# A change to a kernel

A Trainium2 kernel in raw Bass. Each change is traced through the code before it is run; then its result is given, and at the end why.

## The inputs

From the reference program:

~~~python
kernel_name = 'mk_prb_d1_jaxref_r8_d39e0a'
_drawn_inputs = setup_inputs
def setup_inputs(seed: int=0):
    np.random.seed(seed)
    _w = jnp.asarray
    def _L0_attn_setup():
        import jax, jax.numpy as jnp
        import numpy as np
        NUM_BUCKETS = 63
        def _rp_bucket(N):
            rel = jnp.arange(N)[None, :] - jnp.arange(N)[:, None]
            half = NUM_BUCKETS // 2
            return (jnp.clip(rel, -half, half) + half).astype(jnp.int32)
        key = jax.random.key(seed)
        ks = jax.random.split(key, 7)
        B, N, C, H = (4, 128, 128, 16)
        hd = C // H
        g = lambda k, shp, sc: jax.random.normal(k, shp, jnp.float32) * sc
        return {'x': g(ks[0], (B, N, C), 1.0), 'w_qkv': g(ks[1], (3 * C, C), C ** (-0.5)), 'w_proj': g(ks[2], (C, C), C ** (-0.5)), 'b_proj': jnp.zeros((C,), jnp.float32), 'rpe_q_table': g(ks[3], (H, hd, NUM_BUCKETS), 0.02), 'rpe_k_table': g(ks[4], (H, hd, NUM_BUCKETS), 0.02), 'rpe_v_table': g(ks[5], (H, NUM_BUCKETS, hd), 0.02)}
    _L0_attn_in = _L0_attn_setup()
    def _L0_ffn_setup():
        import jax, jax.numpy as jnp
        import numpy as np
        E = 64
        K = 6
        CAP = 64
        ROUTE_SCALE = 1.0
        key = jax.random.key(seed)
        ks = jax.random.split(key, 9)
        B, S, D, I = (2, 128, 128, 88)
        SI = 2 * I
        s = 0.02
        return {'x': jax.random.normal(ks[0], (B, S, D), jnp.float32), 'gate_w': jax.random.normal(ks[1], (E, D), jnp.float32) * s, 'gate_b': jnp.zeros((E,), jnp.float32), 'w1': jax.random.normal(ks[2], (E, I, D), jnp.float32) * s, 'w2': jax.random.normal(ks[3], (E, D, I), jnp.float32) * s, 'w3': jax.random.normal(ks[4], (E, I, D), jnp.float32) * s, 'ws1': jax.random.normal(ks[5], (SI, D), jnp.float32) * s, 'ws2': jax.random.normal(ks[6], (D, SI), jnp.float32) * s, 'ws3': jax.random.normal(ks[7], (SI, D), jnp.float32) * s}
    _L0_ffn_in = _L0_ffn_setup()
    _d = {'L0_attn_x': _L0_attn_in['x'], 'L0_attn_w_qkv': _L0_attn_in['w_qkv'], 'L0_attn_w_proj': _L0_attn_in['w_proj'], 'L0_attn_b_proj': _L0_attn_in['b_proj'], 'L0_attn_rpe_q_table': _L0_attn_in['rpe_q_table'], 'L0_attn_rpe_k_table': _L0_attn_in['rpe_k_table'], 'L0_attn_rpe_v_table': _L0_attn_in['rpe_v_table'], 'L0_ffn_gate_w': _L0_ffn_in['gate_w'], 'L0_ffn_gate_b': _L0_ffn_in['gate_b'], 'L0_ffn_w1': _L0_ffn_in['w1'], 'L0_ffn_w2': _L0_ffn_in['w2'], 'L0_ffn_w3': _L0_ffn_in['w3'], 'L0_ffn_ws1': _L0_ffn_in['ws1'], 'L0_ffn_ws2': _L0_ffn_in['ws2'], 'L0_ffn_ws3': _L0_ffn_in['ws3']}
    _x0 = _d['L0_attn_x']
    _d['L0_attn_x'] = jax.random.normal(jax.random.fold_in(jax.random.key(seed), 1), (4, 1024, 128), dtype=_x0.dtype)
    del _x0
    return _d
def setup_inputs(seed=0):
    import zlib
    import numpy as np
    out = dict(_drawn_inputs(seed))
    spreads = {'L0_attn_b_proj': (0.0, 0.367), 'L0_ffn_gate_b': (0.0, 0.8)}
    factors = {'L0_attn_rpe_q_table': 39.96,
     'L0_attn_rpe_k_table': 64.0,
     'L0_attn_rpe_v_table': 16.493,
     'L0_ffn_gate_w': 8.0,
     'L0_ffn_w1': 8.0,
     'L0_ffn_w2': 8.0,
     'L0_ffn_w3': 8.0,
     'L0_ffn_ws1': 8.0,
     'L0_ffn_ws2': 8.0,
     'L0_ffn_ws3': 8.0}
    for name, (base, spread) in spreads.items():
        noise = np.random.default_rng([zlib.crc32(name.encode()), seed]).standard_normal(out[name].shape)
        drawn = base * np.exp(spread * noise) if base else spread * noise
        out[name] = jnp.asarray(drawn.astype(out[name].dtype))
    for name, factor in factors.items():
        out[name] = (out[name] * factor).astype(out[name].dtype)
    return out
~~~

## The kernel

This version passes the check below. Parts that the changes do not touch are left out, as marked.

~~~python
from contextlib import ExitStack
import concourse.bass as bass
from concourse import mybir
F32 = mybir.dt.float32
BF16 = mybir.dt.bfloat16
I32 = mybir.dt.int32
ALU = mybir.AluOpType
ACT = mybir.ActivationFunctionType
AX = mybir.AxisListType
P = 128
COMBOS = 6
K_PART = [0, 0, 1, 1, 0, 2]
Q_PART = [0, 1, 0, 1, 2, 0]
TILE = 32
# ... lines 15 to 19 left out
ROW_M = 64
ROW_L = 73
ROW_K = 73
ROWS = 79
FAR = ROWS - ROW_M
# ... lines 25 to 28 left out
BIG = 1.0e30
def wait(eng, sem, value):
    if not isinstance(value, int) or value > 0:
        eng.wait_ge(sem, value)
# ... lines 33 to 44 left out
def program(nc, x, wqkvg, w_proj, b_proj, rk_far, rq_far, rk_dist, rq_dist, rv_rows, rv_far,
            gate_b, w13, w2, ws1, ws3, ws2, ident_c, tri_c, kconst_c, vmask_c, slot_c, out):
    B, N, C = x.shape
    T = B * N
    NB = T // P
    G = T // 512
    H = 16
    HD = C // H
    HEADS = B * H
    NJ = N // P
    E = gate_b.shape[1]
    I = w13.shape[3]
# ... lines 57 to 59 left out
    TOPK, CAP = 6, 64
    hm = 30
    ctx = ExitStack()
    with ctx:
        def sb(name, shape, dt=F32):
            return ctx.enter_context(nc.sbuf_tensor(name, shape, dt))
        def sem(name):
            return ctx.enter_context(nc.semaphore(name))
        def dram(name, shape, dt=F32):
# ... lines 69 to 76 stand in the diff
        aj_d = dram("aj_d", [N, P])
        xb_d = dram("xb_d", [E * CAP, C])
        yb_d = dram("yb_d", [E * CAP, C])
        X = sb("X", [P, NB, C])
        XNA = sb("XNA", [P, NB, C])
        VR = sb("VR", [P, B, H, NJ, HD])
        ON = sb("ON", [P, NB, C])
        TV = sb("TV", [P, H, VARS, HD])
        PT = sb("PT", [P, TILE + NJ * N + TILE])
        accm = sb("accm", [P, 2, N])
        Qs = sb("Qs", [ROWS, 4, N], BF16)
        Ks = sb("Ks", [ROWS, 4, N], BF16)
# ... lines 89 to 91 left out
        dq_e = sb("dq_e", [P, N])
        dq_s = sb("dq_s", [P, N])
        aj_e = sb("aj_e", [P, NJ, P])
# ... lines 95 to 103 left out
        ident = sb("ident", [P, P])
# ... lines 105 to 108 left out
        idx = sb("idx", [P, NB, 8], I32)
        wts = sb("wts", [P, TOPK, NB])
# ... lines 111 to 116 stand in the diff
                n *= s
            w = n if dt == F32 else n // 2
            a = t[:, at:at + w]
            if dt != F32:
                a = a.bitcast(dt)
            names = " ".join("abcd"[:len(shape) - 1])
# ... lines 123 to 161 stand in the diff
        wq_s, at = cut(WTf, at, [P, 3 * C + E])
        ws1_s, at = cut(WTf, at, [P, 2 * I])
        ws3_s, at = cut(WTf, at, [P, 2 * I])
        ws2_s, at = cut(WTf, at, [P, 2, C])
        bp_s, at = cut(WTf, at, [P, C])
        cqk, at = cut(WTf, at, [P, 2, 2 * H])
        st6, at = cut(WTf, at, [P, NB, 6])
        mean, at = cut(WTf, at, [P, NB])
        rstd, at = cut(WTf, at, [P, NB])
        tmpn, at = cut(WTf, at, [P, 2, NB])
        assert at <= 3072
        ygf = yg[:, :, :].rearrange("p a b -> p (a b)")
        at = 0
        gb_s, at = cut(ygf, at, [P, E])
        slot_s, at = cut(ygf, at, [P, E])
        trib, at = cut(ygf, at, [P, P], BF16)
        oneb, at = cut(ygf, at, [P, P], BF16)
# ... lines 179 to 188 stand in the diff
        tprt, _ = cut(ew2[:, :], 0, [P, 3, 2, P], BF16)
        W13 = [t[:, 0:8 * I].rearrange("p (m w i) -> p m w i", w=2, i=I) for t in (ew, ygf)]
# ... lines 191 to 194 left out
        EG = [dq_e[0:I, 256 * p:256 * p + 256] for p in range(2)]
        EY = [aj_e[0:CAP, 4 * p:4 * p + 4, :] for p in range(2)]
# ... lines 197 to 209 stand in the diff
        sh_psum, sh_silu, sh_ready, z_psum, z_added = (
            sem("sh_psum"), sem("sh_silu"), sem("sh_ready"), sem("z_psum"), sem("z_added"))
        c_psum, cf_ready, cqk_scaled = sem("c_psum"), sem("cf_ready"), sem("cqk_scaled")
# ... lines 213 to 221 stand in the diff
            sem("s1_ready"), sem("s1_read"), sem("s2_ready"), sem("s2_read"))
        accT_psum, mparts_ready, mrow_psum, mrow_ready = (
            sem("accT_psum"), sem("mparts_ready"), sem("mrow_psum"), sem("mrow_ready"))
        dq_psum, dq_copied, dq_out, dq_in = sem("dq_psum"), sem("dq_copied"), sem("dq_out"), sem("dq_in")
        aj_psum, aj_copied, aj_out = sem("aj_psum"), sem("aj_copied"), sem("aj_out")
        win_in, toe_in, toe_out = [sem("win_in0"), sem("win_in1")], sem("toe_in"), sem("toe_out")
        y_psum, ym_ready = sem("y_psum"), sem("ym_ready")
# ... lines 229 to 247 left out
        def turns(eng, count, body):
            for g in range(2):
                body(g, g % 2, 0)
            with eng.Fori(1, count // 2 - 1) as k:
                for p in range(2):
# ... lines 253 to 258 stand in the diff
            early = G * (HEADS - H) // HEADS
            return {(HEADS, 10): range(0, early // 2), (HEADS + 1, 0): range(early // 2, early),
                    (None, None): range(early, G)}.get((h, s), ())
        def load_rows(eng, e, p, done=None):
            eng.dma_start(XB[p], xb_d[bass.ds(e * 4 * CAP, 4 * CAP), :].rearrange("(a p) c -> p a c", p=P)).then_inc(done or xb_in[p], 16)
        def load_w13(eng, e, p, done=None):
            eng.dma_start(W13[p].rearrange("p m w i -> p (m w i)"),
                          w13[:, bass.ds(e * 4, 4), :, :].rearrange("p m w i -> p (m w i)")).then_inc(done or ew_in[p], 16)
        def load_w2(eng, e, p, done=None):
            eng.dma_start(W2[p][0:I, :, :], w2[:, bass.ds(e * 4, 4), :]).then_inc(done or w2_in[p], 16)
        def batch_of(h):
            b = h // H
            return b if isinstance(h, int) else nc.s_assert_within(
# ... lines 272 to 281 stand in the diff
            def parts_out(dst, src, part, sem_):
                for n in range(0, COMBOS, 2):
# ... lines 284 to 287 left out
                    sp.dma_start(dst[:, n:n + 2, :], view).then_inc(sem_, 16)
# ... lines 289 to 308 left out
            sp.wait_ge(zero_set, 1)
            sp.wait_ge(tv_ready, 1)
            edge = (REACH - DIST) // 2
            for lo, n, src in ((0, edge, Z[0:edge, 0:C]), (edge, DIST, Ym[0:DIST, 0:C]), (edge + DIST, edge, Ym[0:edge, C:2 * C])):
                sp.dma_start(toe_d[:, lo:lo + n, :].rearrange("h m d -> m h d"),
# ... lines 314 to 332 stand in the diff
                parts_out(q_stack[:, :, tok], QP[p], Q_PART, stacks_out[p])
                sp.wait_ge(k_cut, g + 1)
# ... lines 335 to 351 stand in the diff
                b, hh = batch_of(h), h % H
# ... lines 353 to 362 stand in the diff
            def shear(s, J0, J1, t):
                return rows(t, (P * J0 + TILE * s) * P + TILE - 1,
# ... lines 365 to 372 left out
            def iteration(i, c, peeled):
# ... lines 374 to 380 left out
                if on(2):
                    sp.wait_ge(dq_out, 16 * (h + 3))
                    wait(sp, aj_psum, 2 * h + 4)
                    sp.dma_start(dq_s[:, :], rows(dq_d, 1, [[DROW + 1, P], [1, N]])).then_inc(dq_in, 16)
                if on(-1):
                    window_in(h - 1, 1)
# ... lines 387 to 392 stand in the diff
                        sp.wait_ge(wt_in[(c + 1) % 4], 64 * (i + (c + 1) // 4 + 1))
                    sp.dma_start(aj_d.rearrange("(a p) n -> p a n", p=P), aj_e[:, :, :]).then_inc(aj_out, 16)
# ... lines 395 to 432 left out
            for g in range(G):
                sp.wait_ge(pj_add, g + 1)
                sp.dma_start(ov[:, g * 4:g * 4 + 4, :], X[:, g * 4:g * 4 + 4, :]).then_inc(stored, 16)
            sp.wait_ge(stored, 16 * G)
        @block.gpsimd
# ... lines 438 to 446 stand in the diff
                pool.memset(Vst[:, J, :, :, :], 1.0)
            pool.memset(zcol[:, :], 0.0).then_inc(zcol_set, 1)
            pool.sem_inc(pads_set, 1)
            pool.wait_ge(zcol_set, 1)
# ... lines 451 to 479 stand in the diff
            load_w2(pool, 0, 0, turn0_in)
# ... lines 481 to 501 left out
        def _(pe):
            def mm(o, l, r, start=True, stop=True):
                return pe.matmul(o, l, r, start=start, stop=stop, skip_group_check=True)
            pe.sem_inc(fin_psum, 1)
            pe.wait_ge(tabs_in, 48)
            def transposes(g):
# ... lines 508 to 514 stand in the diff
                for q in range(4):
# ... lines 516 to 519 left out
            def group(g, p, k2):
                XTp = XT[:, p, :]
                pe.wait_ge(xt_ready, g + 1)
                wait(pe, cf_ready, g)
                mm(PS[:, 1, :], wq_s[:, 0:C], XTp).then_inc(qk_psum, 1)
                wait(pe, vg_copied, g)
                for q in range(4):
                    ins = mm(PS[:, 3 + q // 2, (q % 2) * 192:(q % 2) * 192 + 192], XT[:, p, q * P:(q + 1) * P],
                             wq_s[:, 2 * C:3 * C + E], start=q % 2 == 0)
                ins.then_inc(vg_psum, 1)
                if not isinstance(g, int) or g > 0:
                    shared_out(g - 1)
                mm(PS[:, 2, :], wq_s[:, C:2 * C], XTp).then_inc(qk_psum, 1)
                mm(PS[0:I, 5, :], ws1_s[:, 0:I], XTp)
                mm(PS[0:I, 6, :], ws3_s[:, 0:I], XTp).then_inc(sh_psum, 1)
                mm(PS[0:I, 7, :], ws1_s[:, I:2 * I], XTp)
                pe.wait_ge(kf_ready, g + 1)
                mm(PS[0:I, 2, :], ws3_s[:, I:2 * I], XTp).then_inc(sh_psum, 1)
                if after(g, G):
                    transposes(g + 1)
                pe.wait_ge(qf_ready, g + 1)
                mm(PS[0:32, 1, :], cqk[:, 0, :], QF)
                mm(PS[32:64, 1, :], cqk[:, 1, :], KF).then_inc(c_psum, 1)
            transposes(0)
            pe.wait_ge(w_in, 16 * 14)
            for v in range(2):
                mm(PS[:, 6, v * P:(v + 1) * P], vm_s[:, v * P:(v + 1) * P], rvf_s, start=v == 0)
            ins = mm(PS[:, 7, 0:C], rev_s[0:DIST, :], rvr_s)
# ... lines 548 to 563 stand in the diff
                    t = 4 * J + s
                    w = span(TILE * (t - 1), TILE * (t + 2), half)
# ... lines 566 to 637 left out
            def misc_free(h, *which):
                for s, v, *per in which:
                    most = HEADS
                    wait(pe, s, (per[0] if per else 1) * (v if not isinstance(v, int) else min(v, most)))
            def project(groups, heads):
# ... lines 643 to 650 left out
                for g in groups:
# ... lines 652 to 655 left out
                    for q in range(4):
                        ins = mm(PS[:, 2 + g % 2, q * P:(q + 1) * P], accm[:, g % 2, q * P:(q + 1) * P], wp[:, :], start=q == 0)
                    ins.then_inc(pj_y, 1)
# ... lines 659 to 665 stand in the diff
                        unit(i, c + 1, s, 0)
# ... lines 667 to 694 left out
                    if s in (5, 7) and on(2):
# ... lines 696 to 701 left out
                        for a in range(4):
                            J = 4 * part + a
# ... lines 704 to 706 left out
                        for a in range(4):
                            J = 4 * part + a
# ... lines 709 to 711 left out
                    if s == 13 and on(-1):
                        misc_free(h, (mrow_ready, h + 1), (on_ready, h - 1), (aj_copied, h + 3, 2), (dq_copied, h + 4))
                        pe.wait_ge(toe_in, 16 * h)
# ... lines 715 to 720 stand in the diff
                            ins = mm(PS[TILE * q:TILE * q + HD, 4 + (c - 1) % 2, 0:256], ysel[:, q, :], Ym[:, :], start=False)
# ... lines 722 to 768 left out
        def _(act):
# ... lines 770 to 775 left out
            def group(g, p, k2):
                act.wait_ge(qk_psum, 2 * g + 1)
                wait(act, stacks_out[p], STORES * k2)
                wait(act, q_cut, g)
                wait(act, c_psum, g)
                act.activation(QF, PS[:, 1, :], ACT.Copy, scale=SC)
                act.activation(QP[p][:, 0, :], PS[:, 1, :], ACT.Copy, scale=SC).then_inc(qf_ready, 1)
                act.wait_ge(qk_psum, 2 * g + 2)
                wait(act, k_cut, g)
                act.activation(KF, PS[:, 2, :], ACT.Copy)
                act.activation(KP[p][:, 0, :], PS[:, 2, :], ACT.Copy).then_inc(kf_ready, 1)
                wait(act, sh_ready, 2 * g)
                for a in range(2):
                    act.wait_ge(sh_psum, 2 * g + a + 1)
                    act.activation(EX[0:I, a, :], PS[0:I, 5 + 2 * a, :], ACT.Silu).then_inc(sh_silu, 1)
                if after(g, G):
                    columns(g + 1, 1 - p)
                act.wait_ge(c_psum, g + 1)
                wait(act, c_cut, g)
# ... lines 795 to 810 stand in the diff
                act.activation(PT[:, TILE + N * J + 512 * half:TILE + N * J + 512 * half + 512],
                               PS[:, 2 + u % 2, :], ACT.Exp).then_inc(s2_read, 1)
# ... lines 813 to 818 left out
            def iteration(i, c, peeled):
                h = 4 * i + c
                on = lambda n: (not peeled) or 0 <= c + n < HEADS
                for s in range(SLOTS):
# ... lines 823 to 834 left out
                    if s == 11 and on(3):
                        act.wait_ge(dq_psum, h + 4)
                        wait(act, dq_out, 16 * (h + 3))
                        act.activation(dq_e[:, :], MISC, ACT.Copy).then_inc(dq_copied, 1)
                    if s in (5, 7) and on(2):
                        part = (s - 5) // 2
                        act.wait_ge(ajk_psum, 2 * h + 5 + part)
                        wait(act, aj_out, 16 * (h + 2))
# ... lines 843 to 848 stand in the diff
                        exps(i, c - 1, s + SLOTS - LAG)
# ... lines 850 to 884 left out
        def _(dve):
            n = [0]
            def step(ins):
                n[0] += 1
                ins.then_inc(dve_step, 1)
                dve.wait_ge(dve_step, n[0])
            dve.wait_ge(x_in, 64)
            for k in range(NB):
                ins = dve.bn_stats(st6[:, k, :], X[:, k, :])
            ins.then_inc(bn_done, 1)
# ... lines 895 to 903 left out
            step(dve.tensor_scalar(rstd, rstd, 1e-5, None, ALU.add))
            dve.sem_inc(stats_ready, 1)
# ... lines 906 to 915 stand in the diff
            def shared_add(g):
# ... lines 917 to 923 stand in the diff
                    k[0] += 1
                    ins.then_inc(dve_step, 1)
                    dve.wait_ge(dve_step, g * PER + (base + k[0]))
                if after(g, G):
                    rows_of(g + 1)
                dve.wait_ge(xn_ready, g + 1)
# ... lines 930 to 945 left out
                ins.then_inc(vg_copied, 1)
                if not isinstance(g, int) or g > 0:
                    shared_add(g - 1)
# ... lines 949 to 954 stand in the diff
            step(dve.tensor_copy(mx[:, 0, 0:2], tres[:, :, LOW]))
            step(dve.tensor_tensor(tres[:, :, :], tres[:, :, :], mx[:, 0, 0:2].unsqueeze(2).broadcast_to([P, 2, P]), ALU.subtract))
# ... lines 957 to 972 left out
            hd = lambda a: a.rearrange("p (h d) -> p h d", h=H)
            dve.tensor_tensor(hd(Ym[:, C:2 * C]), TV[:, :, 1, :], TV[:, :, 0, :], ALU.subtract)
# ... lines 975 to 1038 stand in the diff
            def project(groups):
                dve.wait_ge(y_added, 5 * NB + 1)
                for g in groups:
# ... lines 1042 to 1057 stand in the diff
                    if on(1) and s >= 2:
                        dve.wait_ge(s1_ready, SLOTS * (h + 1) + s + 1)
                        dst = accm[:, (c + 1) % 2, 512 * (s % 2):512 * (s % 2) + 512]
                        dve.wait_ge(s1_read, SLOTS * (h + 1) + max(2, s - 1))
                        dve.tensor_tensor(dst, PS[:, s % 2, :], dst, ALU.max).then_inc(s1_read, 1)
# ... lines 1063 to 1081 left out
                    if s == 9 and on(-2):
                        hh = h - 2
# ... lines 1084 to 1087 left out
                        dst = ON[:, :, :].rearrange("p (b j) (h d) -> p b h j d", b=B, h=H)[
# ... lines 1089 to 1091 left out
                    if s in (5, 7) and on(2):
# ... lines 1093 to 1097 left out
                        dve.tensor_tensor(w, q6, w, ALU.add).then_inc(aj_copied, 1)
                    if s == 13 and on(-1):
                        dve.wait_ge(y_psum, h)
                        wait(dve, rel_done, h - 1)
                        dve.tensor_tensor(Ym[:, :].rearrange("p (t a x) -> p a t x", t=NJ, x=4),
# ... lines 1103 to 1114 stand in the diff
            def silu(e, p, k):
                dve.wait_ge(ex_silu, e + 1)
                wait(dve, ex_y, e - 1)
                dve.tensor_tensor(EG[p], PS[0:I, 2 + p, 256:512], EH[p], ALU.mult).then_inc(ex_g, 1)
# ... lines 1119 to 1122 left out
def kernel(**inputs):
# ... lines 1124 to 1127 left out
    H, HD, NBK = a["attn_rpe_q_table"].shape
    C = H * HD
    E, D = a["ffn_gate_w"].shape
    I = a["ffn_w1"].shape[1]
# ... lines 1132 to 1187 left out
~~~

## The check

Each version is built for the chip and then run in the instruction-level simulator with its race detector on. The run must end, and the outputs must be finite and agree with the reference within bounds. A version can fail by a data race, a semaphore race, a deadlock, NaN or inf, wrong values, a read of memory that it has not written, or a refusal by the build. The simulator fills memory that was never written with NaN and refuses most reads of bytes that still belong to an earlier tile. The race detector takes semaphore waits and drains, with what follows from them, as order. Queue order serves between TensorE's matmuls and transposes, except in the row-tile case below; on another engine it does not order a compute instruction's write after an earlier compute instruction's read, whatever the distance. It also counts as data races, when nothing orders them, two engines on one PSUM bank and 32-partition quadrant, reads included; two matmuls from different row tiles of one tiling mode into one bank and quadrant; and two Pool instructions in which different Q7 cores both read or both write the same 16 partitions, the cores being counted from each operand's start partition. A wait on an engine's compute instruction covers its earlier compute instructions. Most reads of SBUF or PSUM bytes last written under another tensor's name are refused, padding included.

## Change 1, to the kernel above

~~~diff
--- before.py
+++ after.py
@@ -69,8 +69,9 @@
             return nc.dram_tensor(name, shape, dt, kind="Internal").ap()
         q_stack = dram("q_stack", [H * HD, COMBOS, T], BF16)
         k_stack = dram("k_stack", [H * HD, COMBOS, T], BF16)
-        q_far = dram("q_far", [H, FAR, T], BF16)
-        k_far = dram("k_far", [H, FAR, T], BF16)
+        q_far = dram("q_far", [H, 6, T], BF16)
+        k_far = dram("k_far", [H, 6, T], BF16)
+        zero_d = dram("zero_d", [3, N], BF16)
         tab_stack = dram("tab_stack", [H * HD, COMBOS, 2, P], BF16)
         dq_d = dram("dq_d", [P, DROW])
         toe_d = dram("toe_d", [H, REACH, HD])
@@ -111,6 +112,7 @@
         ew = sb("ew", [P, 4 * 2 * I])
         ew2 = sb("ew2", [P, 4 * C])
         exb = sb("exb", [P, 2, C])
+        LG = sb("LG", [P, NB, E])
         def cut(t, at, shape, dt=F32):
             n = 1
             for s in shape[1:]:
@@ -123,39 +125,38 @@
             kw = {"abcd"[k]: shape[k + 1] for k in range(len(shape) - 1)}
             return (a.rearrange(f"p ({names}) -> p {names}", **kw) if len(shape) > 2 else a), at + w
         at = 0
-        LG, at = cut(PT, at, [P, NB, E])
-        RB, at = cut(PT, at, [P, NB, E])
-        RC, at = cut(PT, at, [P, NB, E])
-        RD, at = cut(PT, at, [P, NB, E])
         ONf = ON[:, :, :].rearrange("p a b -> p (a b)")
-        at = 0
-        RV66, at = cut(ONf, at, [P, NB, E + 2])
-        maskb, at = cut(ONf, at, [P, NB, E], BF16)
-        half_total, at = cut(ONf, at, [P, E], BF16)
+        QB = NB // 4
+        at = NB * C // 2
+        RB, at = cut(ONf, at, [P, QB, E])
+        RC, at = cut(ONf, at, [P, QB, E])
+        RD, at = cut(ONf, at, [P, QB, E])
+        maskb, at = cut(ONf, at, [P, QB, E], BF16)
+        prevb, at = cut(ONf, at, [P, QB, E], BF16)
         assert at <= NB * C
+        RV66, at = cut(ew, 0, [P, QB, E + 2])
         accf = accm[:, :, :].rearrange("p a b -> p (a b)")
-        prevb, at = cut(accf, 0, [P, NB, E], BF16)
         WPf = WP[:, :, :].rearrange("p a b -> p (a b)")
         TOEf = TOE[:, :, :].rearrange("p a b -> p (a b)")
-        XN, at = cut(accf, 0, [P, 4, C])
-        XT, at = cut(accf, at, [P, 2, 512])
+        XT, at = cut(accf, 0, [P, 2, 512])
         QF, at = cut(accf, at, [P, 512])
-        CF, QR = dq_e[:, 0:512], dq_e[:, 512:N]
+        CF, fz = cut(PT, 0, [P, 512])
+        QR, fz = cut(PT, fz, [P, 512])
         KR, CR = WPf[:, 0:512], WPf[:, 512:N]
-        QP = [cut(dq_s, 0, [P, 3, 512], BF16)[0]]
+        QP0, fz = cut(PT, fz, [P, 3, 512], BF16)
+        QP = [QP0]
         KP = [cut(TOEf, 0, [P, 3, 512], BF16)[0]]
         CP = [cut(TOEf, 768, [P, 3, 512], BF16)[0]]
-        fz = 0
-        QP1, fz = cut(ONf, fz, [P, 3, 512], BF16)
-        KP1, fz = cut(ONf, fz, [P, 3, 512], BF16)
-        CP1, fz = cut(ONf, fz, [P, 3, 512], BF16)
+        QP1, fz = cut(PT, fz, [P, 3, 512], BF16)
+        KP1, fz = cut(PT, fz, [P, 3, 512], BF16)
+        CP1, fz = cut(PT, fz, [P, 3, 512], BF16)
         QP.append(QP1)
         KP.append(KP1)
         CP.append(CP1)
-        KF, fz = cut(ONf, fz, [P, 512])
-        Z, fz = cut(ONf, fz, [P, 1024])
-        aje = aj_e[:, :, :].rearrange("p a b -> p (a b)")
-        EX, at = cut(aje, 0, [P, 2, 512])
+        KF, fz = cut(PT, fz, [P, 512])
+        EX, fz = cut(PT, fz, [P, 2, 512])
+        Z, fz = cut(PT, fz, [P, 1024])
+        assert fz <= TILE + NJ * N
         WTf = WT[:, :, :, :].rearrange("p a b c -> p (a b c)")
         at = 0
         HG, at = cut(WTf, at, [P, 2, 512])
@@ -179,10 +180,10 @@
         rmax, at = cut(ygf, at, [P, NB])
         rsum, at = cut(ygf, at, [P, NB])
         top8, at = cut(ygf, at, [P, NB, 8])
+        carry, at = cut(ygf, at, [P, E], BF16)
         assert at <= TOPK * C
         rvr_s = WPf[0:DIST, N:N + C]
         rev_s = WPf[:, N + C:N + 2 * C]
-        ones = ew[0:H, C:C + 512].bitcast(BF16)
         vm_s = WPf[0:2, N + 2 * C:N + 2 * C + 2 * P]
         rvf_s = ew[0:2, 0:C]
         tres = exb
@@ -197,13 +198,13 @@
         PS = ctx.enter_context(nc.psum_tensor("PS", [P, 8, 512], F32))
         MISC = PS[:, 6:8, :].rearrange("p a b -> p (a b)")
         w_in, x_in, c_in, tabs_in = sem("w_in"), sem("x_in"), sem("c_in"), sem("tabs_in")
-        zero_set, one_set, zeros_out, ones_out, zcol_set = (
-            sem("zero_set"), sem("one_set"), sem("zeros_out"), sem("ones_out"), sem("zcol_set"))
+        zero_set, one_set, zeros_out, xb_zeroed, zcol_set = (
+            sem("zero_set"), sem("one_set"), sem("zeros_out"), sem("xb_zeroed"), sem("zcol_set"))
         psum_zeroed, pads_set = sem("psum_zeroed"), sem("pads_set")
         dve_step, cut_step = sem("dve_step"), sem("cut_step")
         bn_done, max_step, rden_ready = sem("bn_done"), sem("max_step"), sem("rden_ready")
         stats_ready, rstd_ready = sem("stats_ready"), sem("rstd_ready")
-        xn_ready, xna_copied = sem("xn_ready"), sem("xna_copied")
+        xn_ready, c_half = sem("xn_ready"), sem("c_half")
         xt_psum, xt_ready, qk_psum, qf_ready, kf_ready = (
             sem("xt_psum"), sem("xt_ready"), sem("qk_psum"), sem("qf_ready"), sem("kf_ready"))
         vg_psum, vg_copied = sem("vg_psum"), sem("vg_copied")
@@ -213,9 +214,9 @@
         q_cut, k_cut, c_cut, stacks_out = sem("q_cut"), sem("k_cut"), sem("c_cut"), [sem("stacks_out0"), sem("stacks_out1")]
         tv_psum, tv_ready, tabs_cut, tabs_out = (
             sem("tv_psum"), sem("tv_ready"), sem("tabs_cut"), sem("tabs_out"))
-        route_max, route_exp, mask_ready, pos_psum, pos_read, idx_ready, wts_ready = (
+        route_max, route_exp, mask_ready, pos_psum, pos_read, idx_ready, pt_free = (
             sem("route_max"), sem("route_exp"), sem("mask_ready"), sem("pos_psum"), sem("pos_read"),
-            sem("idx_ready"), sem("wts_ready"))
+            sem("idx_ready"), sem("pt_free"))
         stack_in = [sem(f"stack_in{r}") for r in range(4)]
         wt_in = [sem(f"wt_in{r}") for r in range(4)]
         s1_ready, s1_read, s2_ready, s2_read = (
@@ -253,6 +254,9 @@
                     body(2 * k + p, p, k)
             for g in range(count - 2, count):
                 body(g, g % 2, g // 2)
+        def routing(h):
+            q, j = divmod(h + 3, 6)
+            return (q, j) if 0 <= q < 4 else (None, None)
         def after(g, count, n=1):
             return not isinstance(g, int) or g + n < count
         def projected(h, s):
@@ -272,10 +276,10 @@
                 b, 0, B - 1, skip_runtime_bounds_check_because="the loops' heads are below HEADS")
         def rows(t, offset, pattern):
             return bass.AP(t.tensor, offset, pattern)
-        STACKS = 16 * 5
+        STACKS = 16 * 7
         STORES = 16 * (3 + 3 + 4)
-        ONES = 16 * 5 * (T // 1024)
-        ZEROS = 16 * (2 + E * CAP // 1024 + 3 * (T // 1024))
+        ZEROS = 16 * 3
+        XB_ZEROS = 16 * (E * CAP // 1024)
         block = ctx.enter_context(nc.Block())
         @block.sync
         def _(sp):
@@ -314,19 +318,7 @@
                              src.rearrange("p (h d) -> p h d", h=H)).then_inc(toe_out, 16)
             sp.dma_start(dq_d[:, 0:N], Z[:, :]).then_inc(zeros_out, 16)
             sp.dma_start(dq_d[:, N:DROW], Z[:, 0:P]).then_inc(zeros_out, 16)
-            for n in range(E * CAP // 1024):
-                sp.dma_start(xb_d[n * 1024:(n + 1) * 1024, :].rearrange("(p a) n -> p (a n)", p=P),
-                             Z[:, :]).then_inc(zeros_out, 16)
-            Zb = Z[0:H, :].bitcast(BF16)
-            for n in range(3):
-                for m in range(T // 1024):
-                    sp.dma_start(q_far[:, n, m * 1024:(m + 1) * 1024], Zb[:, 0:1024]).then_inc(zeros_out, 16)
-            sp.wait_ge(one_set, 1)
-            one3 = ones.unsqueeze(1).broadcast_to([H, 3, 1024])
-            for m in range(T // 1024):
-                cols = slice(m * 1024, (m + 1) * 1024)
-                for dst, n in ((q_far, 6), (q_far, 12), (k_far, 0), (k_far, 3), (k_far, 9)):
-                    sp.dma_start(dst[:, n:n + 3, cols], one3).then_inc(ones_out, 16)
+            sp.dma_start(zero_d, Z[0:3, 0:N // 2].bitcast(BF16)).then_inc(zeros_out, 16)
             def stores(g, p, k2):
                 tok = bass.ds(g * 512, 512)
                 sp.wait_ge(q_cut, g + 1)
@@ -335,17 +327,16 @@
                 parts_out(k_stack[:, :, tok], KP[p], K_PART, stacks_out[p])
                 sp.wait_ge(c_cut, g + 1)
                 for m in range(2):
-                    sp.dma_start(q_far[:, 3 + 6 * m:6 + 6 * m, tok], CP[p][16 * m:16 * m + 16, :, :]).then_inc(stacks_out[p], 16)
-                    sp.dma_start(k_far[:, 6 + 6 * m:9 + 6 * m, tok], CP[p][32 + 16 * m:48 + 16 * m, :, :]).then_inc(stacks_out[p], 16)
-            turns(sp, G, stores)
+                    sp.dma_start(q_far[:, 3 * m:3 * m + 3, tok], CP[p][16 * m:16 * m + 16, :, :]).then_inc(stacks_out[p], 16)
+                    sp.dma_start(k_far[:, 3 * m:3 * m + 3, tok], CP[p][32 + 16 * m:48 + 16 * m, :, :]).then_inc(stacks_out[p], 16)
+            for g in range(G):
+                stores(g, g % 2, g // 2)
             sp.wait_ge(zeros_out, ZEROS)
             for p in range(2):
                 sp.wait_ge(stacks_out[p], STORES * (G // 2))
             sp.wait_ge(tabs_out, 96)
             sp.wait_ge(toe_out, 48)
             sp.wait_ge(pads_set, 1)
-            sp.wait_ge(ones_out, ONES)
-            sp.wait_ge(idx_ready, 1)
             sp.wait_ge(psum_zeroed, 1)
             def load_stacks(i, c):
                 h, r = (4 * i + c) % HEADS, c % 4
@@ -353,10 +344,13 @@
                 tok = bass.ds(b * N, N)
                 qs = q_stack.rearrange("(h d) n t -> h (d n) t", h=H)[bass.ds(hh, 1), :, tok].rearrange("a n t -> (a n) t")
                 sp.dma_start(Qs[0:48, r, :], qs).then_inc(stack_in[r], 16)
-                sp.dma_start(Qs[ROW_M:ROWS, r, :], q_far[bass.ds(hh, 1), :, tok].rearrange("a n t -> (a n) t")).then_inc(stack_in[r], 16)
+                sp.dma_start(Qs[ROW_M:ROW_M + 3, r, :], zero_d).then_inc(stack_in[r], 16)
+                sp.dma_start(Qs[ROW_M + 6:ROW_M + 12, r, :], q_far[bass.ds(hh, 1), :, tok].rearrange("a n t -> (a n) t")).then_inc(stack_in[r], 16)
                 ks = k_stack.rearrange("(h d) n t -> h (d n) t", h=H)[bass.ds(hh, 1), :, tok].rearrange("a n t -> (a n) t")
                 sp.dma_start(Ks[0:48, r, :], ks).then_inc(stack_in[r], 16)
-                sp.dma_start(Ks[ROW_M:ROWS, r, :], k_far[bass.ds(hh, 1), :, tok].rearrange("a n t -> (a n) t")).then_inc(stack_in[r], 16)
+                for m, row in ((0, ROW_M + 3), (1, ROW_M + 12)):
+                    sp.dma_start(Ks[row:row + 3, r, :],
+                                 k_far[bass.ds(hh, 1), 3 * m:3 * m + 3, tok].rearrange("a n t -> (a n) t")).then_inc(stack_in[r], 16)
                 sp.dma_start(tab[0:48, r, :, :],
                              tab_stack.rearrange("(h d) n v p -> h (d n) v p", h=H)[bass.ds(hh, 1), :, :, :].rearrange(
                                  "a n v p -> (a n) v p")).then_inc(stack_in[r], 16)
@@ -387,6 +381,10 @@
                 if on(3):
                     wait(sp, s2_ready, SLOTS * h)
                     load_stacks(i, c + 3)
+                if c == -3:
+                    for n in range(E * CAP // 1024):
+                        sp.dma_start(xb_d[n * 1024:(n + 1) * 1024, :].rearrange("(p a) n -> p (a n)", p=P),
+                                     Z[:, :]).then_inc(xb_zeroed, 16)
                 if on(2):
                     sp.wait_ge(aj_copied, 2 * h + 6)
                     if not peeled or c + 1 >= 0:
@@ -438,9 +436,9 @@
         def _(pool):
             pool.memset(Z, 0.0).then_inc(zero_set, 1)
             pool.dma_start(trib, tri_c).then_inc(c_in, 16)
-            pool.memset(ones, 1.0)
             pool.memset(oneb, 1.0).then_inc(one_set, 1)
-            pool.memset(Ks[:, :, :], 0.0)
+            pool.memset(Ks[0:ROW_M, :, :], 0.0)
+            pool.memset(Ks[ROW_M:ROWS, :, :], 1.0)
             pool.memset(Qs[:, :, :], 1.0)
             pool.memset(tab[:, :, :, :], 0.0)
             for J in range(2):
@@ -451,29 +449,29 @@
             zero_row = zcol[:, :].broadcast_to([P, 512])
             pool.wait_ge(c_in, 16)
             def group(g, p, k2):
-                pool.wait_ge(xn_ready, g + 1)
-                pool.tensor_copy(XNA[:, bass.ds(g * 4, 4), :], XN).then_inc(xna_copied, 1)
-                for m, (F, R, Pt, rdy, done, np_) in enumerate(
-                        ((KF, KR, KP[p], kf_ready, k_cut, P), (CF, CR, CP[p], cf_ready, c_cut, 64))):
-                    def gstep(ins, k):
-                        ins.then_inc(cut_step, 1)
-                        pool.wait_ge(cut_step, g * 6 + (3 * m + k))
-                    pool.wait_ge(rdy, g + 1)
-                    gstep(pool.tensor_tensor(R[0:np_, :], F[0:np_, :], Pt[0:np_, 0, :], ALU.subtract), 1)
-                    gstep(pool.tensor_tensor(Pt[0:np_, 1, :], R[0:np_, :], zero_row[0:np_, :], ALU.add), 2)
-                    gstep(pool.tensor_tensor(R[0:np_, :], R[0:np_, :], Pt[0:np_, 1, :], ALU.subtract), 3)
-                    pool.tensor_tensor(Pt[0:np_, 2, :], R[0:np_, :], zero_row[0:np_, :], ALU.add).then_inc(done, 1)
-            turns(pool, G, group)
-            pool.wait_ge(idx_ready, 1)
-            pool.wait_ge(xna_copied, G)
+                def gstep(ins, k):
+                    ins.then_inc(cut_step, 1)
+                    pool.wait_ge(cut_step, g * 4 + k)
+                pool.wait_ge(kf_ready, g + 1)
+                gstep(pool.tensor_tensor(KR, KF, KP[p][:, 0, :], ALU.subtract), 1)
+                gstep(pool.tensor_tensor(KP[p][:, 1, :], KR, zero_row, ALU.add), 2)
+                gstep(pool.tensor_tensor(KR, KR, KP[p][:, 1, :], ALU.subtract), 3)
+                pool.tensor_tensor(KP[p][:, 2, :], KR, zero_row, ALU.add).then_inc(k_cut, 1)
+                pool.wait_ge(c_half, g + 1)
+                gstep(pool.tensor_tensor(CR[0:64, :], CR[0:64, :], CP[p][0:64, 1, :], ALU.subtract), 4)
+                pool.tensor_tensor(CP[p][0:64, 2, :], CR[0:64, :], zero_row[0:64, :], ALU.add).then_inc(c_cut, 1)
+            for g in range(G):
+                group(g, g % 2, g // 2)
+            pool.wait_ge(xn_ready, G)
+            pool.wait_ge(xb_zeroed, XB_ZEROS)
             for blk in range(NB):
+                pool.wait_ge(idx_ready, blk // QB + 1)
                 for k in range(TOPK):
                     pool.indirect_dma_start(
                         out=xb_d, out_offset=bass.IndirectOffsetOnAxis(ap=idx[:, blk, k:k + 1], axis=0),
                         in_=XNA[:, blk, :], in_offset=None, bounds_check=E * CAP - 1, oob_is_err=False,
                     ).then_inc(scattered, 16)
             pool.wait_ge(tabs_out, 96)
-            pool.wait_ge(ones_out, ONES)
             pool.wait_ge(scattered, 16 * NB * TOPK)
             load_rows(pool, 0, 0, turn0_in)
             load_w13(pool, 0, 0, turn0_in)
@@ -508,7 +506,7 @@
                 pe.wait_ge(xn_ready, g + 1)
                 wait(pe, z_added, g - 1)
                 for q in range(4):
-                    ins = pe.transpose(PS[:, 0, q * P:(q + 1) * P], XN[:, q, :], ident[:, :])
+                    ins = pe.transpose(PS[:, 0, q * P:(q + 1) * P], XNA[:, 4 * g + q, :], ident[:, :])
                 ins.then_inc(xt_psum, 1)
             def shared_out(g):
                 pe.wait_ge(sh_ready, 2 * g + 2)
@@ -548,16 +546,14 @@
             ins.then_inc(tv_psum, 1)
             pe.wait_ge(tv_ready, 1)
             pe.wait_ge(cqk_scaled, 1)
-            turns(pe, G, group)
+            for g in range(G):
+                group(g, g % 2, g // 2)
             shared_out(G - 1)
-            pe.wait_ge(mask_ready, 1)
-            pe.wait_ge(z_added, G)
-            for m in range(NB // 8):
-                mm(PS[:, m, :], trib, maskb[:, 8 * m:8 * m + 8, :].rearrange("p a e -> p (a e)"), stop=False)
-                mm(PS[:, m, :], oneb, prevb[:, 8 * m:8 * m + 8, :].rearrange("p a e -> p (a e)"),
-                   start=False).then_inc(pos_psum, 1)
-            pe.wait_ge(pos_read, 1)
             pe.wait_ge(psum_zeroed, 1)
+            def positions(q):
+                pe.wait_ge(mask_ready, q + 1)
+                mm(PS[:, 7, :], trib, maskb[:, :, :].rearrange("p a e -> p (a e)"), stop=False)
+                mm(PS[:, 7, :], oneb, prevb[:, :, :].rearrange("p a e -> p (a e)"), start=False).then_inc(pos_psum, 1)
             def bias(bank, half, J, r):
                 ins = None
                 for s in range(4):
@@ -659,7 +655,10 @@
             def iteration(i, c, peeled):
                 h = 4 * i + c
                 on = lambda n: (not peeled) or 0 <= c + n < HEADS
+                q_r, j_r = routing(h)
                 for s in range(SLOTS):
+                    if s == 0 and j_r == 2:
+                        pe.wait_ge(pos_read, q_r + 1)
                     if projected(h if peeled else -1, s):
                         project(projected(h, s), HEADS - H)
                     if on(1):
@@ -715,6 +714,9 @@
                         for part in range(2):
                             pe.wait_ge(win_in[part], 16 * h)
                         near(h - 1)
+                    if s == 13 and j_r == 1:
+                        misc_free(h, (dq_copied, h + 4))
+                        positions(q_r)
                     if s == 15 and on(-1):
                         pe.wait_ge(ym_ready, h)
                         for q in range(4):
@@ -795,16 +797,18 @@
                 act.activation(CF[0:64, :], PS[0:64, 1, :], ACT.Copy)
                 act.activation(CP[p][0:64, 0, :], PS[0:64, 1, :], ACT.Copy).then_inc(cf_ready, 1)
             columns(0, 0)
-            turns(act, G, group)
-            act.wait_ge(route_max, 1)
-            act.activation(RB[:, :, :].rearrange("p a e -> p (a e)"), RB[:, :, :].rearrange("p a e -> p (a e)"),
-                           ACT.Exp).then_inc(route_exp, 1)
+            for g in range(G):
+                group(g, g % 2, g // 2)
+            def route_exps(q):
+                act.wait_ge(route_max, q + 1)
+                act.activation(RB[:, :, :].rearrange("p a e -> p (a e)"), RB[:, :, :].rearrange("p a e -> p (a e)"),
+                               ACT.Exp).then_inc(route_exp, 1)
             def exps(i, c, u):
                 h = 4 * i + c
                 act.wait_ge(s2_ready, SLOTS * h + u + 1)
                 J, half = u // 2, u % 2
                 if isinstance(h, int) and h == 0 and u == 0:
-                    act.wait_ge(wts_ready, 1)
+                    act.wait_ge(pt_free, 1)
                 if half == 0:
                     wait(act, pv_done, NJ * (h - 1) + J + 1)
                     wait(act, win_in[J // 4], 16 * h)
@@ -843,6 +847,8 @@
                         act.activation(aj_e[:, 4 * part:4 * part + 4, 0:DIST],
                                        PS[:, 7, :].rearrange("p (a n) -> p a n", n=P)[:, :, 0:DIST],
                                        ACT.Copy).then_inc(ajk_copied, 1)
+                    if s == 7 and routing(h)[1] == 0:
+                        route_exps(routing(h)[0])
                     if s >= LAG and on(0):
                         exps(i, c, s - LAG)
                     if s < LAG and on(-1):
@@ -906,10 +912,8 @@
             dve.wait_ge(rstd_ready, 1)
             step(dve.reciprocal(rstd, rstd))
             def rows_of(g):
-                wait(dve, xt_psum, g)
-                wait(dve, xna_copied, g)
                 for q in range(4):
-                    ins = dve.tensor_scalar(XN[:, q, :], X[:, bass.ds(g * 4 + q, 1), :].rearrange("p a c -> p (a c)"),
+                    ins = dve.tensor_scalar(XNA[:, 4 * g + q, :], X[:, bass.ds(g * 4 + q, 1), :].rearrange("p a c -> p (a c)"),
                                             mean[:, bass.ds(g * 4 + q, 1)], rstd[:, bass.ds(g * 4 + q, 1)],
                                             ALU.subtract, ALU.mult)
                 ins.then_inc(xn_ready, 1)
@@ -917,7 +921,11 @@
                 dve.wait_ge(z_psum, g + 1)
                 dve.tensor_tensor(X[:, bass.ds(g * 4, 4), :], X[:, bass.ds(g * 4, 4), :],
                                   PS[:, 0, :].rearrange("p (q c) -> p q c", q=4), ALU.add).then_inc(z_added, 1)
-            PER = 3
+            PER = 4
+            def far_half(g, p, gstep):
+                dve.wait_ge(cf_ready, g + 1)
+                gstep(dve.tensor_tensor(CR[0:64, :], CF[0:64, :], CP[p][0:64, 0, :], ALU.subtract))
+                dve.tensor_copy(CP[p][0:64, 1, :], CR[0:64, :]).then_inc(c_half, 1)
             def group(g, p, k2):
                 k = [0]
                 def gstep(ins):
@@ -949,6 +957,7 @@
                 for a in range(2):
                     dve.wait_ge(sh_silu, 2 * g + a + 1)
                     dve.tensor_tensor(HG[0:I, a, :], PS[0:I, 6 if a == 0 else 2, :], EX[0:I, a, :], ALU.mult).then_inc(sh_ready, 1)
+                far_half(g, p, gstep)
                 assert k[0] == PER
             rows_of(0)
             dve.wait_ge(tabs_in, 48)
@@ -975,64 +984,76 @@
             ins = dve.tensor_tensor(hd(Ym[:, 0:C]), hd(PS[:, 7, 0:C]), TV[:, :, 0, :], ALU.subtract)
             ins.then_inc(tv_ready, 1)
             base = n[0]
-            turns(dve, G, group)
+            for g in range(G):
+                group(g, g % 2, g // 2)
             shared_add(G - 1)
             n[0] = base + PER * G
-            dve.wait_ge(zeros_out, ZEROS)
-            for p in range(2):
-                dve.wait_ge(stacks_out[p], STORES * (G // 2))
             def over_e(a):
-                return a.unsqueeze(2).broadcast_to([P, NB, E])
-            dve.wait_ge(z_added, G)
-            dve.wait_ge(vg_copied, G)
-            step(dve.tensor_reduce(rmax, LG, AX.X, ALU.max))
-            step(dve.tensor_tensor(RB, LG, over_e(rmax), ALU.subtract))
-            dve.sem_inc(route_max, 1)
-            dve.wait_ge(route_exp, 1)
-            step(dve.tensor_reduce(rsum, RB, AX.X, ALU.add))
-            step(dve.reciprocal(rsum, rsum))
-            step(dve.tensor_tensor(LG, RB, over_e(rsum), ALU.mult))
-            dve.memset(RV66[:, :, E:E + 2], BIG)
-            step(dve.tensor_tensor(RV66[:, :, 0:E], LG, gb_s[:, :].unsqueeze(1).broadcast_to([P, NB, E]), ALU.add))
-            for blk in range(NB):
-                ins = dve.max(top8[:, blk, :], RV66[:, blk, :])
-            step(ins)
-            for blk in range(NB):
-                ins = dve.match_replace(RV66[:, blk, :], top8[:, blk, :], RV66[:, blk, :], -BIG)
-            step(ins)
-            step(dve.tensor_scalar(maskb, RV66[:, :, 0:E], -BIG, None, ALU.is_equal))
-            dve.wait_ge(xna_copied, G)
-            half = NB // 2
-            dve.memset(prevb[:, 0, :], 0.0)
-            step(dve.tensor_copy(prevb[:, half + 1, :], maskb[:, half, :]))
-            for blk in range(1, half):
-                dve.tensor_tensor(prevb[:, blk, :], prevb[:, blk - 1, :], maskb[:, blk - 1, :], ALU.add)
-                if blk < half - 1:
-                    ins = dve.tensor_tensor(prevb[:, half + blk + 1, :], prevb[:, half + blk, :], maskb[:, half + blk, :], ALU.add)
+                return a.unsqueeze(2).broadcast_to([P, QB, E])
+            def weights(q, k):
+                b8 = slice(QB * q, QB * q + QB)
+                step(dve.tensor_tensor(RB, RC, top8[:, b8, k:k + 1].broadcast_to([P, QB, E]), ALU.is_equal))
+                step(dve.tensor_tensor(RB, RB, RD, ALU.mult))
+                step(dve.tensor_reduce(wts[:, k, b8], RB, AX.X, ALU.add))
+            def previous(b):
+                step(dve.tensor_tensor(prevb[:, b, :], prevb[:, b - 1, :], maskb[:, b - 1, :], ALU.add))
+            def route(q, j, s):
+                b8 = slice(QB * q, QB * q + QB)
+                blocks = range(QB * q, QB * q + QB)
+                if (j, s) == (0, 6):
+                    step(dve.tensor_reduce(rmax[:, b8], LG[:, b8, :], AX.X, ALU.max))
+                    dve.tensor_tensor(RB, LG[:, b8, :], over_e(rmax[:, b8]), ALU.subtract).then_inc(route_max, 1)
+                if (j, s) == (0, 11):
+                    dve.wait_ge(route_exp, q + 1)
+                    step(dve.tensor_reduce(rsum[:, b8], RB, AX.X, ALU.add))
+                    step(dve.reciprocal(rsum[:, b8], rsum[:, b8]))
+                    step(dve.tensor_tensor(LG[:, b8, :], RB, over_e(rsum[:, b8]), ALU.mult))
+                if (j, s) == (0, 14):
+                    dve.memset(RV66[:, :, E:E + 2], BIG)
+                    step(dve.tensor_tensor(RV66[:, :, 0:E], LG[:, b8, :], gb_s[:, :].unsqueeze(1).broadcast_to([P, QB, E]), ALU.add))
+                    for blk in blocks:
+                        ins = dve.max(top8[:, blk, :], RV66[:, blk - QB * q, :])
                     step(ins)
-                else:
-                    step(dve.memset(prevb[:, half, :], 0.0))
-            step(dve.tensor_tensor(half_total, prevb[:, half - 1, :], maskb[:, half - 1, :], ALU.add))
-            step(dve.tensor_tensor(prevb[:, half:, :], prevb[:, half:, :],
-                                   half_total.unsqueeze(1).broadcast_to([P, half, E]), ALU.add))
-            dve.sem_inc(mask_ready, 1)
-            dve.wait_ge(one_set, 1)
-            for m in range(NB // 8):
-                dve.wait_ge(pos_psum, m + 1)
-                pos = PS[:, m, :].rearrange("p (a e) -> p a e", e=E)
-                b8 = slice(8 * m, 8 * m + 8)
-                step(dve.scalar_tensor_tensor(out=RD[:, b8, :], in0=pos, scalar=float(CAP), in1=maskb[:, b8, :],
-                                              op0=ALU.is_lt, op1=ALU.mult))
-                step(dve.tensor_tensor(RC[:, b8, :], pos, slot_s[:, :].unsqueeze(1).broadcast_to([P, 8, E]), ALU.add))
-                step(dve.tensor_tensor(RC[:, b8, :], RC[:, b8, :], RD[:, b8, :], ALU.mult))
-            dve.sem_inc(pos_read, 1)
-            for blk in range(NB):
-                ins = dve.max(top8[:, blk, :], RC[:, blk, :])
-            step(ins)
-            step(dve.tensor_scalar(RV66[:, :, 0:8], top8, 0.5, 2.0 * E * CAP, ALU.is_lt, ALU.mult))
-            step(dve.tensor_tensor(RV66[:, :, 0:8], RV66[:, :, 0:8], top8, ALU.add))
-            step(dve.tensor_scalar(RV66[:, :, 0:8], RV66[:, :, 0:8], -1.0, None, ALU.add))
-            dve.tensor_copy(idx[:, :, :], RV66[:, :, 0:8]).then_inc(idx_ready, 1)
+                if (j, s) == (1, 6):
+                    for blk in blocks:
+                        ins = dve.match_replace(RV66[:, blk - QB * q, :], top8[:, blk, :], RV66[:, blk - QB * q, :], -BIG)
+                    step(ins)
+                    if q == 0:
+                        step(dve.memset(carry, 0.0))
+                if (j, s) == (1, 8):
+                    step(dve.tensor_copy(prevb[:, 0, :], carry))
+                    step(dve.tensor_scalar(maskb, RV66[:, :, 0:E], -BIG, None, ALU.is_equal))
+                    for b in range(1, 4):
+                        previous(b)
+                if (j, s) == (1, 11):
+                    for b in range(4, QB):
+                        previous(b)
+                    dve.tensor_tensor(carry, prevb[:, QB - 1, :], maskb[:, QB - 1, :], ALU.add).then_inc(mask_ready, 1)
+                if (j, s) == (1, 14):
+                    dve.wait_ge(pos_psum, q + 1)
+                    pos = PS[:, 7, :].rearrange("p (a e) -> p a e", e=E)
+                    step(dve.tensor_tensor(RC, pos, slot_s[:, :].unsqueeze(1).broadcast_to([P, QB, E]), ALU.add))
+                    dve.scalar_tensor_tensor(out=RD, in0=pos, scalar=float(CAP), in1=maskb,
+                                             op0=ALU.is_lt, op1=ALU.mult).then_inc(pos_read, 1)
+                if (j, s) == (2, 6):
+                    dve.wait_ge(pos_read, q + 1)
+                    step(dve.tensor_tensor(RC, RC, RD, ALU.mult))
+                    for blk in blocks:
+                        ins = dve.max(top8[:, blk, :], RC[:, blk - QB * q, :])
+                    step(ins)
+                if (j, s) == (2, 8):
+                    at = RV66[:, :, 0:8]
+                    step(dve.tensor_scalar(at, top8[:, b8, :], 0.5, 2.0 * E * CAP, ALU.is_lt, ALU.mult))
+                    step(dve.tensor_tensor(at, at, top8[:, b8, :], ALU.add))
+                    step(dve.tensor_scalar(at, at, -1.0, None, ALU.add))
+                    dve.tensor_copy(idx[:, b8, :], at).then_inc(idx_ready, 1)
+                if (j, s) == (2, 11):
+                    step(dve.tensor_tensor(RD, RD, LG[:, b8, :], ALU.mult))
+                    weights(q, 0)
+                if s in (6, 11) and 3 <= j:
+                    k = 2 * j - 5 + (s == 11)
+                    if k < TOPK:
+                        weights(q, k)
             dve.memset(PS[:, 4, 0:256], 0.0)
             step(dve.memset(PS[:, 5, 0:256], 0.0))
             dve.memset(aj_e[:, :, DIST:P], 0.0)
@@ -1042,16 +1063,10 @@
                     dve.wait_ge(pj_y, g + 1)
                     dve.tensor_tensor(X[:, g * 4:g * 4 + 4, :], X[:, g * 4:g * 4 + 4, :],
                                       PS[:, 2 + g % 2, :].rearrange("p (a c) -> p a c", a=4), ALU.add).then_inc(pj_add, 1)
-            def weights(k):
-                step(dve.tensor_tensor(RB, RC, top8[:, :, k:k + 1].broadcast_to([P, NB, E]), ALU.is_equal))
-                step(dve.tensor_tensor(RB, RB, RD, ALU.mult))
-                step(dve.tensor_reduce(wts[:, k, :], RB, AX.X, ALU.add))
             dve.sem_inc(psum_zeroed, 1)
             def iteration(i, c, peeled):
                 h = 4 * i + c
                 on = lambda m: (not peeled) or 0 <= c + m < HEADS
-                if peeled and c == -3:
-                    step(dve.tensor_tensor(RD, RD, LG, ALU.mult))
                 for s in range(SLOTS):
                     if projected(h if peeled else -1, s):
                         project(projected(h, s))
@@ -1103,12 +1118,17 @@
                                           PS[:, 6, 0:256].rearrange("p (a t x) -> p a t x", t=NJ, x=4),
                                           ymask[:, :].unsqueeze(1).unsqueeze(1).broadcast_to([P, 8, NJ, 4]),
                                           ALU.mult).then_inc(ym_ready, 1)
-                if peeled and c < 0:
-                    for k in range(2 * c + 6, 2 * c + 8):
-                        weights(k)
-                if peeled and c == -1:
+                    q_r, j_r = routing(h)
+                    if q_r is not None:
+                        route(q_r, j_r, s)
+                if c == -1:
+                    dve.wait_ge(zeros_out, ZEROS)
+                    dve.wait_ge(xb_zeroed, XB_ZEROS)
+                    dve.wait_ge(toe_out, 48)
+                    for p in range(2):
+                        dve.wait_ge(stacks_out[p], STORES * (G // 2))
                     dve.memset(PT[:, 0:TILE], 0.0)
-                    dve.memset(PT[:, TILE + NJ * N:], 0.0).then_inc(wts_ready, 1)
+                    dve.memset(PT[:, TILE + NJ * N:], 0.0).then_inc(pt_free, 1)
             steps = iterations(dve, iteration)
             next(steps)
             dve.wait_ge(dq_out, 16 * (hm + 3))
~~~

### Trace

1. Hunks in order.
- DRAM: `q_far`, `k_far` shrink to 6 rows; new `zero_d` [3, N] bf16.
- `LG` becomes its own tensor, 32·64·4 = 8 KiB per partition.
- Cuts: `RB`, `RC`, `RD`, `maskb`, `prevb` (QB = 8 blocks) in the upper half of `ON`; `RV66` in `ew`; `CF`, `QR`, `QP0`, `QP1`, `KP1`, `CP1`, `KF`, `EX`, `Z` in `PT`; `XN` removed.
- `carry` in `yg`; `ones` removed.
- Semaphores `xb_zeroed`, `c_half`, `pt_free`; `routing(h)`; STACKS 7·16, ZEROS 48, XB_ZEROS 64.
- SP: `zero_d` store, unrolled stores, `ones_out` and `idx_ready` waits dropped, seven stack loads, `xb_d` zeroing at `c == -3`.
- Pool: `Ks` memset split, K cut only plus half of the C cut, scatter gated per quarter.
- PE: transposes read `XNA`; `positions(q)` in bank 7 at s = 13.
- ACT: `route_exps` at s = 7; `pt_free` wait.
- DVE: `rows_of` writes `XNA`, `far_half`, `route` inside iterations, `pt_free`.

2. Shapes. N = 1024, NB = 32, G = 8, NJ = 8. `PT` cuts in floats: 512+512+4·768+512+1024+1024 = 6656 ≤ 32+8192. `ON` cuts: 2048+3·512+2·256 = 4096 = NB·C. `RV66` is 528 floats in `ew` of 704. `carry` adds 32 floats to `yg`: 64+64+64+64+32+32+256+32 = 608 ≤ 768. The SBUF total with `LG` cannot be formed, since most of lines 89 to 108 are left out.

3. Counts. ZEROS: two `dq_d` stores plus `zero_d` = 48. Stack loads: Qs 3, Ks 3, tab 1 = 7·16. XB_ZEROS: 4096/1024 = 4 DMAs = 64. Does `if c == -3` fire once, and is `routing(h)` given an integer? `iterations` is left out. `dve.wait_ge(dq_out, 16 * (hm + 3))` with `hm = 30` follows `next(steps)`, and `divmod(h + 3, 6)` with `0 <= q < 4` needs an integer h for h = −3..20. Negative c belongs to the peeled start, so `c == -3` counts once; the peel length is unseen.

4. Far rows. Old Qs rows 64..78: zeros 64–66, CP 67–69, ones 70–72, CP 73–75, ones 76–78. Old Ks: ones 64–69, CP 70–72, ones 73–75, CP 76–78. New Qs: zeros 64–66, ones 67–69, CP 70–75, ones 76–78. New Ks: ones 64–66, CP 67–69, ones 70–72, ones 73–75, CP 76–78. The two middle products swap places and the sum over rows 64–72 is unchanged; rows from ROW_L = 73 keep their content. Ones come from the memsets, which no load overwrites. How `tab` pairs with these rows is left out.

5. `zero_d` is stored after `zero_set` and loaded after `sp.wait_ge(zeros_out, ZEROS)`, so the DRAM round trip is ordered.

6. Do the memsets precede the stack loads? `pool.sem_inc(pads_set, 1)` is a sequencer increment issued before `wait_ge(zcol_set, 1)`, and the Trainium skill, PSUM — Partial Sum Buffer, warns that such an increment is no completion signal. The chain through `stacks_out`, `k_cut` and Pool's later instructions covers the earlier memsets. The new `Ks[64:79]` memset follows `Ks[0:64]`: both only write, on partitions 0–63 and 64–78. Counted from each start, no partition is written by both, so the Q7 rule finds no shared 16 partitions.

7. C cut across engines. ACT writes `CF` and `CP[p][.,0]` after `wait(act, c_cut, g)`. DVE `far_half(g)` waits `cf_ready` g+1 and writes `CR`. Pool read `CR` in group g−1 ending in `c_cut` = g, which ACT waited before `cf_ready` g+1: closed. Pool waits `c_half` g+1 before updating `CR`. DVE's read of `CF` precedes `c_half`, then `c_cut`, then ACT's next write. `CP[p][.,1]` against the store of group g−2: ACT waited `stacks_out[p]`. `cut_step` runs 1,2,3,4 for g = 0 and 29..32 for g = 7. PER = 4 adds the `far_half` step to three.

8. `rows_of` writes fresh `XNA` blocks, so dropping `xt_psum` and `xna_copied` loses nothing. `shared_add(g)` writes X blocks read by `rows_of(g)`, behind `dve.wait_ge(xn_ready, g + 1)`.

9. `PT` reuse. Is the head-0 write to `PT` behind every front-end reader? `pt_free` follows waits on `zeros_out`, `xb_zeroed`, `toe_out` and `stacks_out`, which cover `Z` and all parts. `KF` is read by PE before `c_psum` → `cf_ready` → `stacks_out`. `EX` is read by DVE before later steps. `aj_e` and `dq_s` no longer alias anything early.

10. Route, q = 0 (h = −3..2). At (0,6) `RB` is written after a step; `vg_copied` was covered by later steps. ACT at s = 7 waits `route_max`, which DVE gives at s = 6; DVE waits `route_exp` at s = 11: forward in time. At (0,14) the `RV66` memset follows a step; `ew[0:2, 0:C]` (`rvf_s`) was read before `tv_psum`.

11. (1,8) and (1,11). `carry` is memset at q = 0, then rewritten at (1,11) after steps cover its read; the next read is six heads later. For q = 1, `prevb` and `maskb` are rewritten after `pos_read` q and steps, which follow `pos_psum`. `RD` at (1,14) is written after a step; `idx` copy's read of `RV66` is covered by (2,11). `weights` k: 0 at (2,11), then 1,2 (j=3), 3,4 (j=4), 5 (j=5, s=6): all six.

12. Bank 7. `positions` at h = −2, 4, 10, 16 waits `dq_copied` h+4, which follows ACT's MISC copy at s = 11 and covers ACT's earlier `ajk` copy of bank 7. DVE's `q6` read at s = 5, 7 precedes `mask_ready` at s = 11 with steps between. `near(h - 1)` may use bank 6 or 7; the DVE reader printed is `PS[:, 6, 0:256]`. DVE reads bank 7 at s = 14; PE waits `pos_read` at s = 0 of the next head before reusing it. PE at s = 15 uses banks 4/5. PE work at s = 14 in bank 7 is not printed. `trib` is ordered through Pool's `c_in` wait and `k_cut`; `oneb` likewise.

13. `ON` upper half holds batches 2–3, first written at head 32 (h = 34); routing ends at h = 20. `ew` and `yg` are reloaded after `scattered` reaches all 192 scatters, which follows `idx_ready` = 4 at h = 17. `load_w13(pool, 0, 0)` writes `ew`; `RV66`'s last read is the `idx` copy: closed. `weights(3, ·)` at h = 17..20 still reads `top8` in `yg`; a load of `W13[1]` or gather into `yg` would need to be later, and those lines (395–432 and 481–501) are left out. The former `wts_ready` had one printed waiter, ACT.

14. Weighing. No printed line shows a certain fault. The riskiest accesses are DVE's read of bank 7 at (1,14), closed by `pos_psum` and `pe.wait_ge(pos_read, q_r + 1)`, and the late `top8` reads against `yg` reuse, decided by unseen lines. Space growth of 8 KiB and integer h in the loops remain open. A race would be the likeliest failure, but the printed lines point to a pass.

Verdict before the run: it passes the check (chance of passing: 57 in 100).

### Result

The version failed with a data race.

~~~text
RaceCondition: Serialization hazard (Pool instruction with Q7 core 4 writing SBUF partitions 64-79 then Pool instruction with Q7 core 0 writing SBUF partitions 64-79): the earlier instruction is Pool instruction #7 and engine Pool is only synchronized with Pool instructions through #4 when the current instruction issues; two Q7 cores both reading, or both writing, the same 16 SBUF partitions at the same time can corrupt data and hang the Pool engine (seen on trn2 hardware). Make the Pool engine wait for the earlier instruction's completion before it issues the current one.
Earlier instruction:
I-2183 :  PL Memset out=[dt.bfloat16@yg_set+384:[[1536, 128], [1, 128]]] mode=Const constant=16256  update:S[one_set]++1
Current instruction:
I-2185 :  PL Memset out=[dt.bfloat16@Ks_set+262144:[[4096, 15], [1, 4096]]] mode=Const constant=16256 
~~~

## Trying a fix

The message pairs I-2183, the memset of `oneb` in `yg` over 128 partitions, with I-2185, the change's `pool.memset(Ks[ROW_M:ROWS, :, :], 1.0)`. Cores are counted from each operand's start: `oneb` starts at 0, so core 4 writes 64-79; the new memset starts at 64 with 15 partitions, so core 0 writes them. Different tensors do not help. Pool is synchronized only through #4, while the earlier memset is #7. Step 6 compared only the two `Ks` memsets. The next memset, `Qs`, starts at 0 and meets the same slip on the other side. A repair needs waits on both sides, or only operands starting at 0. The second is smaller: fill all of `Ks` with ones, wait, then zero `Ks[0:ROW_M]`; the wait orders the overlapping writes.

~~~diff
--- before.py
+++ after.py
@@ -437,7 +437,8 @@
             pool.memset(Z, 0.0).then_inc(zero_set, 1)
             pool.dma_start(trib, tri_c).then_inc(c_in, 16)
-            pool.memset(oneb, 1.0).then_inc(one_set, 1)
+            pool.memset(oneb, 1.0)
+            pool.memset(Ks[:, :, :], 1.0).then_inc(one_set, 1)
+            pool.wait_ge(one_set, 1)
             pool.memset(Ks[0:ROW_M, :, :], 0.0)
-            pool.memset(Ks[ROW_M:ROWS, :, :], 1.0)
             pool.memset(Qs[:, :, :], 1.0)
             pool.memset(tab[:, :, :, :], 0.0)
~~~

Every memset printed in this run of Pool code now starts at partition 0, so 64-79 belong to core 4 each time. `one_set` still ends at 1, and its completion covers `oneb` as well. Rows 0-63 of `Ks` end as zeros and 64-78 as ones, as the change intended. The wait depends only on the `Ks` memset that Pool issues just before it, so it cannot deadlock. The run stopped early, so a fault in the routing, in bank 7 or in `yg` reuse may still show. Chance of passing: 66 in 100.

The patched version passed the check.

The pass bears out the cause: `oneb` and the `Ks` ones memset still have no wait between them, but both now start at partition 0, so each 16-partition group keeps one core. The patch thus cures the fault and keeps the change's plan for `Ks`, though it was not run on a chip. It gives up filling each row of `Ks` once, writing rows 0–63 twice with a Pool wait between. Whether that wait is needed was not tested alone, nor was the predicted conflict with `Qs` ever reported. The two repairs that the try names are not the only ones: the rule asks only that no two unsynchronized Pool instructions both read, or both write, the same 16 partitions with different cores.

## Why change 1 failed

The check's rule decides: cores are counted from each operand's start partition, and two unsynchronized Pool instructions may not both read, or both write, the same 16 partitions with different cores, whatever tensors they touch. Before the change the printed Pool memsets near `oneb` all started at partition 0, so each group had one core. The Trainium skill, GPSIMD Engine Reference, agrees that consecutive Pool instructions are no barrier between cores; the hazard is real on trn2.

The trace in hindsight. Step 6 visited the line and closed it wrongly: "Counted from each start, no partition is written by both, so the Q7 rule finds no shared 16 partitions." That holds for the pair tested, but the step never worked out which core writes 64–78, nor looked beyond that pair. The same hunk prints the `oneb` memset two lines above (the kernel cuts `oneb` as `[P, P]`), and the `Qs` memset on the next line, with no Pool wait among them.

Step 14's "No printed line shows a certain fault" is therefore false: the fault stands in printed lines at Pool's start. Its "the printed lines point to a pass" and the verdict fall with it, and the accesses it called the riskiest are not the ones that failed. The trace named no second fault. The points left open in steps 2, 3 and 13 stand unchanged in the patched version, which passed.

To carry over. When a change adds or moves a Pool compute instruction, or drops a wait between two, number the Q7 cores from each operand's start partition. Compare them with every Pool instruction not ordered against it by a wait or a drain, whatever tensor that one touches. If two such instructions both read, or both write, the same 16 partitions with different cores, the version fails the check.
